# A change to a kernel

A Trainium2 kernel in raw Bass. Each change is traced through the code before it is run; then its result is given, and at the end why.

## The inputs

From the reference program:

~~~python
kernel_name = 'mk_cond_seq_d2_seqx_r4_c2bbf0'
~~~

The reference program's inputs, by name, type and shape:

~~~text
x: float32 [4, 512, 256]
cond_256: float32 [4, 64]
L0_cond_Wd: float32 [128, 256]
L0_cond_bd: float32 [128]
L0_cond_Wu: float32 [256, 128]
L0_cond_bu: float32 [256]
L0_cond_Wdd: float32 [32768, 64]
L0_cond_bdd: float32 [32768]
L0_cond_Wdu: float32 [32768, 64]
L0_cond_bdu: float32 [32768]
L1_cond_attn_gamma_w: float32 [256, 64]
L1_cond_attn_beta_w: float32 [256, 64]
L1_cond_W_q: float32 [256, 256]
L1_cond_W_k: float32 [256, 256]
L1_cond_W_v: float32 [256, 256]
L1_cond_W_o: float32 [256, 256]
L1_cond_attn_alpha_w: float32 [256, 64]
L1_cond_ffn_gamma_w: float32 [256, 64]
L1_cond_ffn_beta_w: float32 [256, 64]
L1_cond_gate_w: float32 [1024, 256]
L1_cond_hidden_w: float32 [1024, 256]
L1_cond_out_w: float32 [256, 1024]
L1_cond_out_b: float32 [256]
L1_cond_ffn_alpha_w: float32 [256, 64]
~~~

## The kernel

This version passes the check below. Parts that the changes do not touch are left out, as marked.

~~~python
import numpy as np
import concourse.bass as bass
from concourse import mybir
from contextlib import ExitStack
F32, F32R, BF16, I32 = mybir.dt.float32, mybir.dt.float32r, mybir.dt.bfloat16, mybir.dt.int32
ALU = mybir.AluOpType
ACT = mybir.ActivationFunctionType
AX_X = mybir.AxisListType.X
P = 128
EPS = 1e-6
DELTA = 0.1
def adapter_block_kernel(nc, x, cond, Wd, bd, Wu, bu, Wdd, bdd, Wdu, bdu, cond_ws, Wq, Wk, Wv, Wo,
                         gate_w, hidden_w, out_w, out_b, out):
    B, L, D = x.shape
    BN = Wd.shape[0]
    HC = cond.shape[1]
    DH = 16
    NH = D // DH
    F = gate_w.shape[0]
    DC = D // P
    FC = F // P
    NT = L // P
    G = NH // 4
    HH = NH // DC
    SCALE = (NH / D) ** 0.5
    assert BN == P and HC == 64 and L == 512 and DC == 2 and NT == 4 and G == 4
    with ExitStack() as ctx:
        def sem(name):
            return ctx.enter_context(nc.semaphore(name))
        end_of = [16512]
        def place(name, shape, dt=F32, at=None):
            size = (2 if dt == BF16 else 4) * int(np.prod(shape[1:]))
            start = end_of[0] if at is None else at
            if at is None:
                end_of[0] = -(-(start + size) // 32) * 32
            assert start + size <= 229344, (name, start + size)
            return nc.alloc_sbuf_tensor_at(name, shape, dt, offset=start)
        ps = ctx.enter_context(nc.psum_tensor("ps", [P, 8, 512], F32))
        dw_scr = nc.dram_tensor("dw_scr", (2, 8, 2, 64, P), F32).ap()
        qk_scr = nc.dram_tensor("qk_scr", (2, 3, D, L), BF16).ap()
# ... lines 41 to 61 left out
        NPR = 3
# ... lines 63 to 65 left out
        Q_PARTS, K_PARTS = (0, 0, 1, 1, 0, 2), (0, 1, 0, 1, 2, 0)
        KMAX, KALL = 6 * DH, 6 * DH + 2
# ... lines 68 to 98 left out
        NST = 4
        dd_in = place("dd_in", [P, NST, 2048])
        qkvo_in = place("qkvo_in", [P, 4, DC, D])
        wo_pad = place("wo_pad", [P, DC, G, 4, 32])
        ddT = place("ddT", [P, 2, 4, 512])
        dw_out = place("dw_out", [P, 2, 4, 512])
        base_in = place("base_in", [P, 512])
        bias_in = place("bias_in", [P, 512])
        cw_in = place("cw_in", [P, 6, 2, HC])
        cwT = place("cwT", [P, 6, P])
        crows = place("crows", [32, P])
        csel = place("csel", [P, 32])
        end_of[0] = max(end_of[0], loop_end)
        groups = ["cond0", "cond1", "condm", "base", "v"]
        late = ["q", "k", "o0", "o1"] + [f"{w}{k}{half}" for w in "gh" for k in range(DC) for half in range(2)]
        late += [f"w{p}" for p in range(FC // 2)]
        loads_of = {"cond0": "cw", "cond1": "cw", "condm": "cond", "base": "base"}
        NCH = 16
        first_group = [-(-c * len(groups) // NCH) for c in range(NCH + 1)]
        dd_loaded = sem("dd_loaded")
        dd_loaded = [dd_loaded] + [sem(f"dd_loaded{i}") for i in range(1, NST)]
        w_loaded = {n: sem(f"w_loaded_{n}") for n in ("cond", "cw", "base", "v", "qko", "gate", "hidden", "outw", "vec")}
        const_ready = sem("const_ready")
        csel_turned, csel_ready = sem("csel_turned"), sem("csel_ready")
        base_summed = sem("base_summed")
        pad_ready = sem("pad_ready")
        ddT_ready = sem("ddT_ready")
        ddT_copied_a = sem("ddT_copied_a")
        ddT_copied_v = sem("ddT_copied_v")
        dw_ready = sem("dw_ready")
        dw_copied = sem("dw_copied")
        dw_stored = [sem("dw_stored0"), sem("dw_stored1")]
        dw_stored_last = sem("dw_stored_last")
        wt_ready = sem("wt_ready")
        late_ready, late_hi, late_read, late_lo = sem("late_ready"), sem("late_hi"), sem("late_read"), sem("late_lo")
        wt_hi = sem("wt_hi")
        wt_copied = sem("wt_copied")
        cwT_copied = sem("cwT_copied")
        def blocks_of(g):
            if g == "cond0":
                return [(cw_in[:, k, :, :].rearrange("p e h -> p (e h)"), k * P) for k in range(4)]
            if g == "cond1":
                return [(cw_in[:, k, :, :].rearrange("p e h -> p (e h)"), (k - 4) * P) for k in range(4, 6)]
            if g == "base":
                return [(base_in[:, i * P:(i + 1) * P], i * P) for i in range(4)]
            if g in "qkv":
                i = "qkv".index(g)
                return [(qkvo_in[:, i, m, k * P:(k + 1) * P], k * D + m * P) for k in range(DC) for m in range(DC)]
            if g[0] == "o":
                return [(wo_pad[:, m, 2 * int(g[1]) + i, :, :].rearrange("p j r -> p (j r)"), i * D + m * P)
                        for i in range(2) for m in range(DC)]
            if g[0] in "gh":
                w, k, half = "gh".index(g[0]), int(g[1]), int(g[2])
                return [(gh_in[:, w, 4 * half + i, k * P:(k + 1) * P], i * P) for i in range(4)]
            p = int(g[1])
            return [(ow_in[:, m, (2 * p + i) * P:(2 * p + i + 1) * P], i * D + m * P)
                    for i in range(2) for m in range(DC)]
        def kept_at(g, part):
            if g in "qk":
                return wqk[:, "qk".index(g), part, :, :].rearrange("p k n -> p (k n)")
            if g[0] == "o":
                i = 2 * int(g[1])
                return wo[:, part, i:i + 2, :].rearrange("p g n -> p (g n)")
            if g[0] in "gh":
                k, half = int(g[1]), int(g[2])
                return (gw if g[0] == "g" else hw)[:, part, k, half * 512:(half + 1) * 512]
            p = int(g[1])
            return ow[:, part, 2 * p:2 * p + 2, :].rearrange("p f n -> p (f n)")
        def load_name(g):
            if g in loads_of:
                return loads_of[g]
            return {"q": "qko", "k": "qko", "v": "v", "o": "qko", "g": "gate", "h": "hidden", "w": "outw"}[g[0]]
        x_loaded, dw_loaded = sem("x_loaded"), sem("dw_loaded")
        parts_stored = [sem("q_stored"), sem("k_stored")]
        stack_loaded = [sem("stack_loaded0"), sem("stack_loaded1")]
        max_loaded = [sem("max_loaded0"), sem("max_loaded1")]
        out_stored, stack_ones, vones, passed_s = sem("out_stored"), sem("stack_ones"), sem("vones"), sem("passed_s")
        xT_ready, down_ready, up_ready, sum_ready = sem("xT_ready"), sem("down_ready"), sem("up_ready"), sem("sum_ready")
        x1_rows, aob_ready = sem("x1_rows"), sem("aob_ready")
        qk_ready, v_ready = [sem("q_ready"), sem("k_ready")], sem("v_ready")
        xr_copied, x_hi, x_lo, adapter_w = sem("xr_copied"), sem("x_hi"), sem("x_lo"), sem("adapter_w")
        down_act, down_hi, down_lo = sem("down_act"), sem("down_hi"), sem("down_lo")
        x1_moved, x1_ready, x1_sq, x1_sqsum = sem("x1_moved"), sem("x1_ready"), sem("x1_sq"), sem("x1_sqsum")
        xn_scaled, xn_ready, xn_hi, xn_lo = sem("xn_scaled"), sem("xn_ready"), sem("xn_hi"), sem("xn_lo")
        qk_b0, qk_r1, qk_b1, qk_b2, v_copied = (sem("qk_b0"), sem("qk_r1"), sem("qk_b1"),
                                                           sem("qk_b2"), sem("v_copied"))
        rroot_step = [sem("x1_rroot"), sem("x2_rroot")]
        max_ready, max_read, neg_hi, neg_rest, neg_lo = (sem("max_ready"), sem("max_read"), sem("neg_hi"), sem("neg_rest"),
                                                         sem("neg_lo"))
        score_ready, exp_done, pv_done = sem("score_ready"), sem("exp_done"), sem("pv_done")
        rden_spread = sem("rden_spread")
        u_copied, den_ready, rden_ready, rec_ready, o_scaled, o_hi, o_lo = (
            sem("u_copied"), sem("den_ready"), sem("rden_ready"), sem("rec_ready"), sem("o_scaled"), sem("o_hi"), sem("o_lo"))
        wo_ready, x2_ready, x2_sq, x2_sum = sem("wo_ready"), sem("x2_ready"), sem("x2_sq"), sem("x2_sum")
        x2_rows, yn_scaled, y_hi, y_lo = sem("x2_rows"), sem("yn_scaled"), sem("y_hi"), sem("y_lo")
        gate_ready, hid_ready, silu_done, act_ready, act_hi, act_lo = (sem("gate_ready"), sem("hid_ready"), sem("silu_done"),
                                                                       sem("act_ready"), sem("act_hi"), sem("act_lo"))
        outc_done, ffn_ready, bias_added, x3_ready, outT_ready, out_copied = (sem("outc_done"), sem("ffn_ready"), sem("bias_added"), sem("x3_ready"),
                                                                   sem("outT_ready"), sem("out_copied"))
        A_GAMMA, A_BETA, A_ALPHA, F_GAMMA, F_BETA, F_ALPHA = range(6)
        def cvec(kind, b, c):
            return conds[:, kind, bass.ds(2 * b + c, 1)]
        LEAD, UNITS, STEPS = 30, 4, 4 * G
        def entries(step):
            units = range(0, LEAD) if step < 0 else range(LEAD + UNITS * step, LEAD + UNITS * step + UNITS)
            found = []
            for m in units:
                if m < NT * NH:
                    found.append(("unit", m))
                if m >= 17 and (m - 17) % 16 == 0 and (m - 17) // 16 < G:
                    found.append(("turn", (m - 17) // 16))
            return found
        number = {}
        for s in range(-1, STEPS):
            for e in entries(s):
                number[e] = len(number)
        NENT = len(number)
        assert NENT == NT * NH + G and NENT % 2 == 0
        NSOME = 2 * FC - 2
        FIRST_SOME = (2, 1, 2)
        cuts = [sum(FIRST_SOME[:i]) for i in range(len(FIRST_SOME))]
        cuts += [sum(FIRST_SOME) + (len(entries(-1)) - sum(FIRST_SOME)) * i // NSOME for i in range(NSOME + 1)]
        NBEF = len(cuts) - 1
        BEFORE = [entries(-1)[cuts[i]:cuts[i + 1]] for i in range(NBEF)]
        RROOT, C38 = 9, 3.0 / 8.0
        AHEAD = 2
        IN_ATT = {4: ["moved", "xT"], 5: ["xcopy"], 6: ["xsplit"], 8: ["down"], 9: ["relu"], 11: ["up"], 12: ["resid"],
                  13: ["squares"], 15: ["sum"], 16: ["rroot"], 18: ["rows"], 19: ["scale"], 20: ["affine"], 21: ["split"],
                  23: ["q"], 24: ["qsplit"], 25: ["k"], 27: ["ksplit"]}
        for g, halves in enumerate(((8, 9, 10, 12, 14), (16, 17, 18, 19, 20), (24, 25, 26, 27, 28))):
            for h, name in zip(halves, ("ucopy", "den", "recip", "rec", "oscale")):
                at = IN_ATT.setdefault(h, [])
                at.insert(1 if at == ["squares"] else 0, f"{name}{g}")
        MID = ["bank_left", "ucopy3", "outp0", "den3", "recip3", "outp1", "rec3", "oscale3", "outp2", "outp3", "va0", "va1",
               "xtwo", "vcopy0", "back_sum", "va2", "va3", "back_rows", "vcopy1", "back_low", "before0", "gate0", "before1",
               "hid0", "before2"]
        for f in range(1, FC):
            MID += [f"gate{f}", f"before{2 * f + 1}", f"hid{f}", f"before{2 * f + 2}"]
        MID += ["ffn_out", "step0", "result", "step1"]
        FRONT = ["xT", "xcopy", "xsplit", "late0", "late1", "late2", "late3", "down", "relu", "late4", "up", "resid", "squares",
                 "late5", "sum", "rroot", "late6", "rows", "scale", "affine", "split", "late7",
                 "q", "qsplit", "k", "ksplit", "va0", "va1", "va2", "va3", "vcopy0", "vcopy1", "late8", "late9", "late10", "late11"]
        TURNED = next(i for i in range(NBEF) if ("turn", 0) in BEFORE[i]) + 1
        FRONT += ["before0", "late12", "before1", "late13", "before2", "late14", "before3", "late15"]
        FRONT += [f"before{i}" for i in range(4, TURNED + 3)] + ["scores0"]
        FRONT += [f"before{i}" for i in range(TURNED + 3, NBEF)] + ["entries0", "scores1", "entries1"]
        def run_stage(n, table, *args):
            name = n.rstrip("0123456789")
            if name in table:
                table[name](*args, *([int(n[len(name):])] if n != name else []))
        def stages(names, front, back, b, more):
            for n in names:
                if more:
                    run_stage(n, front, b + 1, False)
                run_stage(n, back, b)
        def first_front(front):
            for n in FRONT:
                run_stage(n, front, 0, True)
        def dw_part(g, r):
            return dw_scr[r // 2, :, r % 2].rearrange("p (c g j) n -> g p c (j n)", c=4, g=4)[g]
        def adapter_weights(eng, ops, f):
            eng.wait_ge(dw_loaded, 64 * f + 64)
            ops.tensor_tensor(wa[:, 0], dwl[:], base[:], ALU.add).then_inc(adapter_w, 1)
            eng.wait_ge(adapter_w, 3 * f + 1)
            ops.tensor_tensor(dwl[:], dwl[:], base[:], ALU.add).then_inc(adapter_w, 1)
            eng.wait_ge(adapter_w, 3 * f + 2)
            ops.tensor_tensor(wa[:, 1], dwl[:], wa[:, 0], ALU.subtract).then_inc(adapter_w, 1)
        with nc.Block() as block:
            @block.sync
            def _(sp):
                def load_x(f):
                    sp.dma_start(xnat[:], x[bass.ds(f, 1)].rearrange("b (t p) d -> p (b t) d", p=P)).then_inc(x_loaded, 16)
                def load_dw(f):
                    for m in range(2):
                        for e in range(2):
                            src = dw_scr[m, bass.ds(2 * f + e, 1)].rearrange("o c r n -> r (o c) n")
                            dst = dwl[e:P:2, m * D:(m + 1) * D].rearrange("p (c n) -> p c n", c=2)
                            sp.dma_start(dst, src).then_inc(dw_loaded, 16)
                def load(f):
                    sp.wait_ge(xT_ready, 2 * f)
                    sp.sem_inc(passed_s, 1)
                    sp.wait_ge(adapter_w, 3 * f)
                    sp.sem_inc(passed_s, 1)
                    load_x(f)
                    load_dw(f)
                def stack(f, w, half):
                    st, parts = ((qst, Q_PARTS), (kst, K_PARTS))[w]
                    heads = slice(half * HH, half * HH + HH)
                    sp.wait_ge(parts_stored[w], 16 * f + 16)
                    for slot, part in enumerate(parts):
                        src = qk_scr[w, part, half * P:(half + 1) * P].rearrange("(h d) l -> d h l", d=DH)
                        sp.dma_start(st[DH * slot:DH * slot + DH, heads], src).then_inc(stack_loaded[half], 16)
                def stacks(f, first):
                    for w in range(2):
                        sp.wait_ge(qk_b2, 4 * f + 2 * w + 2)
                        sp.dma_start(qk_scr[w].rearrange("t (c p) l -> p t c l", p=P), qks[w][:]).then_inc(parts_stored[w], 16)
                    if not first:
                        sp.wait_ge(score_ready, 64 * f - 32)
                    stack(f, 0, 0)
                    stack(f, 1, 0)
                    if not first:
                        sp.wait_ge(score_ready, 64 * f)
                    stack(f, 0, 1)
                    stack(f, 1, 1)
                def turns(b, found):
                    for kind, g in found:
                        if kind == "turn":
                            sp.wait_ge(neg_lo, G * b + g + 1)
                            for part in range(2):
                                row = KMAX + part
                                sp.dma_start(qst[row:row + 1, 4 * g:4 * g + 4, :], negrow[:, g, part, :]).then_inc(max_loaded[g % 2], 16)
                def body(b, more, load_next):
                    for s in range(AHEAD, STEPS):
                        turns(b, entries(s))
                    if load_next:
                        load(b + 2)
                    if more:
                        stacks(b + 1, False)
                        for s in range(-1, AHEAD):
                            turns(b + 1, entries(s))
                    sp.wait_ge(out_copied, 2 * b + 2)
                    sp.sem_inc(passed_s, 1)
                    sp.dma_start(out[bass.ds(b, 1)].rearrange("b (t p) d -> p (b t) d", p=P), onat[:]).then_inc(out_stored, 16)
                    sp.wait_ge(out_stored, 16 * b + 16)
                    sp.sem_inc(passed_s, 1)
                def chunk(c):
                    if c >= NST:
                        sp.wait_ge(ddT_ready, 4 * (c - NST + 1))
                    if c < NCH // 2:
                        src = Wdd.rearrange("(n d) h -> n (d h)", d=D)[:, c * 2048:(c + 1) * 2048]
                    else:
                        dc, nb = divmod(c - NCH // 2, 4)
                        src = Wdu.rearrange("(dc dp n) h -> dc dp (n h)", dc=DC, n=BN)[dc][:, nb * 2048:(nb + 1) * 2048]
                    sp.dma_start(dd_in[:, c % NST], src).then_inc(dd_loaded[c % NST], 16)
                chunk(0)
                chunk(1)
                sp.wait_ge(const_ready, 1)
                for e in range(2):
                    sp.dma_start(crows[e:2 * B:2, e * HC:(e + 1) * HC], cond).then_inc(w_loaded["cond"], 16)
                chunk(2)
                for k, w in enumerate(cond_ws):
                    sp.dma_start(cw_in[:, k], w.rearrange("(e p) h -> p e h", p=P)).then_inc(w_loaded["cw"], 16)
                sp.dma_start(base_in[:, 0:D], Wd).then_inc(w_loaded["base"], 16)
                sp.dma_start(base_in[:, D:512], Wu.rearrange("(c p) n -> p c n", p=P)).then_inc(w_loaded["base"], 16)
                sp.dma_start(bias_in[:, 0:D], bdd.rearrange("(n d) -> n d", d=D)).then_inc(w_loaded["base"], 16)
                sp.dma_start(bias_in[:, D:512], bdu.rearrange("(c p n) -> p c n", p=P, n=BN)).then_inc(w_loaded["base"], 16)
                chunk(3)
                sp.dma_start(qkvo_in[:, 2], Wv.rearrange("(m p) k -> p m k", p=P)).then_inc(w_loaded["v"], 16)
                sp.dma_start(bdc[:], bd.rearrange("(p o) -> p o", o=1)).then_inc(w_loaded["vec"], 16)
                for c in range(DC):
                    for to, vec in ((buc, bu), (obc, out_b)):
                        src = vec[c * P:(c + 1) * P].rearrange("(p o) -> p o", o=1)
                        sp.dma_start(to[:, c:c + 1], src).then_inc(w_loaded["vec"], 16)
                for c in range(4, NCH):
                    chunk(c)
                load_x(0)
                for i, w in ((0, Wq), (1, Wk), (3, Wo)):
                    sp.dma_start(qkvo_in[:, i], w.rearrange("(m p) k -> p m k", p=P)).then_inc(w_loaded["qko"], 16)
                sp.wait_ge(dw_copied, NCH)
                for g in range(4):
                    sp.dma_start(dw_part(g, 3), dw_out[32 * g:32 * g + 8, 1]).then_inc(dw_stored_last, 16)
                sp.wait_ge(dw_stored[0], 128)
                sp.wait_ge(dw_stored[1], 64)
                sp.wait_ge(dw_stored_last, 64)
                load_dw(0)
                for row in (KMAX, KMAX + 1):
                    sp.dma_start(kst[row:row + 1, :, :], ones_bf[0:64, :]).then_inc(stack_ones, 16)
                sp.wait_ge(stack_ones, 32)
                sp.dma_start(gh_in[:, 0], gate_w.rearrange("(f p) k -> p f k", p=P)).then_inc(w_loaded["gate"], 16)
                sp.dma_start(gh_in[:, 1], hidden_w.rearrange("(f p) k -> p f k", p=P)).then_inc(w_loaded["hidden"], 16)
                sp.dma_start(ow_in[:], out_w.rearrange("(m p) f -> p m f", p=P)).then_inc(w_loaded["outw"], 16)
                stacks(0, True)
                load(1)
                for s in range(-1, AHEAD):
# ... lines 373 to 378 left out
            def _(pe):
                def dd_transposes(c):
                    pe.wait_ge(dd_loaded[c % NST], 16 * (c // NST + 1))
                    for t in range(4):
                        if c >= 1:
                            pe.wait_ge(ddT_copied_v if t < 2 else ddT_copied_a, 2 * (c - 1) + t % 2 + 1)
                        for i in range(4):
                            j = 4 * t + i
                            mm = pe.transpose(ps[:, t, i * P:(i + 1) * P], dd_in[:, c % NST, j * P:(j + 1) * P], ident[:])
                        mm.then_inc(ddT_ready, 1)
# ... lines 389 to 439 left out
                def s_xT(f, first):
                    pe.wait_ge(x_loaded, 16 * f + 16)
                    for c in range(DC):
                        for t in range(NT):
                            mm = pe.transpose(ps[:, 2 + c, t * P:(t + 1) * P], xnat[:, t, c * P:(c + 1) * P], ident[:])
                        mm.then_inc(xT_ready, 1)
                def s_down(f, first):
                    pe.wait_ge(adapter_w, 3 * f + 3)
                    pe.wait_ge(x_hi, f + 1)
                    for c in range(DC):
                        for pw in range(2):
                            pe.matmul(ps[:, 2, :], wa[:, pw, c * P:(c + 1) * P], xs[:, 0, c, :],
                                      start=(c == 0 and pw == 0), stop=False)
                    pe.wait_ge(x_lo, f + 1)
                    for c in range(DC):
                        mm = pe.matmul(ps[:, 2, :], wa[:, 0, c * P:(c + 1) * P], xs[:, 1, c, :], start=False, stop=(c == DC - 1))
                    mm.then_inc(down_ready, 1)
                def s_up(f, first):
                    pe.wait_ge(down_hi, f + 1)
                    for m in range(DC):
                        for pw in range(2):
                            pe.matmul(ps[:, 2 + m, :], wa[:, pw, D + m * P:D + (m + 1) * P], dns[:, 0, :], start=(pw == 0), stop=False)
                    pe.wait_ge(down_lo, f + 1)
                    for m in range(DC):
                        pe.matmul(ps[:, 2 + m, :], wa[:, 0, D + m * P:D + (m + 1) * P], dns[:, 1, :],
                                  start=False, stop=True).then_inc(up_ready, 1)
                def square_sums(bank, sq, added, b, ready):
                    pe.wait_ge(added, b + 1)
                    for t in range(NT):
                        mm = pe.matmul(ps[:, bank, t:t + 1], sq[:, 0, t * P:(t + 1) * P], ones[:], start=True, stop=True)
                    mm.then_inc(ready, 1)
                def root_rows(bank, n, ready):
                    for t in range(NT):
                        mm = pe.transpose(ps[:, bank, t * P:(t + 1) * P], rst[:, n, 1, t:t + 1].broadcast_to([P, P]), ident[:])
                    mm.then_inc(ready, 1)
                def s_sum(f, first):
                    square_sums(2, xn, x1_sqsum, f, sum_ready)
                def s_rows(f, first):
                    pe.wait_ge(rroot_step[0], RROOT * f + RROOT)
                    root_rows(3, 0, x1_rows)
                def qk(w, f, first):
                    if w == 1 and not first:
                        pe.wait_ge(max_read, NENT * f)
                    for m in range(DC):
                        bank = 2 * (1 - w) + m
                        for c in range(DC):
                            if w == 0 and m == 0:
                                pe.wait_ge(xn_hi, DC * f + c + 1)
                            for pw in range(2):
                                pe.matmul(ps[:, bank, :], wqk[:, w, pw, c, m * P:(m + 1) * P], xs[:, 0, c, :],
                                          start=(c == 0 and pw == 0), stop=False)
                        for c in range(DC):
                            if w == 0 and m == 0:
                                pe.wait_ge(xn_lo, DC * f + c + 1)
                            mm = pe.matmul(ps[:, bank, :], wqk[:, w, 0, c, m * P:(m + 1) * P], xs[:, 1, c, :],
                                           start=False, stop=(c == DC - 1))
                        mm.then_inc(qk_ready[w], 1)
                def s_va(f, first, i):
                    if i == 0:
                        pe.wait_ge(xn_ready, DC * f + DC)
                    for c in range(DC):
                        mm = pe.matmul(ps[:, 4 + i // 2, (i % 2) * D:(i % 2 + 1) * D], xn[:, c, i * P:(i + 1) * P], wv[:, c, :],
                                       start=(c == 0), stop=(c == DC - 1))
                    if i % 2:
                        mm.then_inc(v_ready, 1)
                def maxima(b, entry):
                    kind, m = entry
                    e = number[entry]
                    bank = e % 2
                    if e >= 2:
                        pe.wait_ge(max_read, NENT * b + e - 1)
                    if kind == "turn":
                        pe.wait_ge(max_read, NENT * b + number[("unit", 16 * m + 15)] + 1)
                        pe.transpose(ps[0:16, bank, 0:P], negmax[:, 4 * m:4 * m + 4, :].rearrange("p h t -> p (h t)"),
                                     ident[:]).then_inc(max_ready, 1)
                        return
                    h, t = divmod(m, NT)
                    if h % HH == 0 and t == 0:
                        pe.wait_ge(stack_loaded[h // HH], 192 * b + 192)
                    pe.matmul(ps[:, bank, :], qst[0:KMAX, h, t * P:(t + 1) * P], kst[0:KMAX, h, :],
                              start=True, stop=True).then_inc(max_ready, 1)
                def s_before(f, first, i):
                    for entry in BEFORE[i]:
                        maxima(f, entry)
                def score(b, s, j):
                    g, kt = divmod(s, 4)
                    if kt == 0 and j == 0:
                        pe.wait_ge(max_loaded[g % 2], 64 * b + 32 * (g // 2) + 32)
                    t = 4 * s + j
                    if t >= 2:
                        pe.wait_ge(exp_done, 64 * b + t - 1)
                    pe.matmul(ps[:, 4 + t % 2, :], kst[0:KALL, 4 * g + j, kt * P:(kt + 1) * P], qst[0:KALL, 4 * g + j, :],
                              start=True, stop=True).then_inc(score_ready, 1)
                def values(b, s):
                    g, kt = divmod(s, 4)
                    pe.wait_ge(exp_done, 64 * b + 4 * s + 4)
                    if kt == 0 and g >= 1:
                        pe.wait_ge(u_copied, G * b + g)
                    for j in range(4):
                        mm = pe.matmul(ps[32 * j:32 * j + 32, 7, :], vaug[:, kt, 4 * g + j, :], probs[:, s % NPR, j, :],
                                       start=(kt == 0), stop=(kt == 3), skip_group_check=True)
                    mm.then_inc(pv_done, 1)
                def s_den(b, g):
                    pe.wait_ge(u_copied, G * b + g + 1)
                    if g >= 1:
                        pe.wait_ge(o_scaled, G * b + g)
                    for t in range(NT):
                        mm = pe.transpose(ps[:, 6, t * P:(t + 1) * P], u[:, t * P:(t + 1) * P], ident[:])
                    mm.then_inc(den_ready, 1)
                def s_rec(b, g):
                    pe.wait_ge(rden_spread, G * b + g + 1)
                    for t in range(NT):
                        mm = pe.transpose(ps[:, 6, t * P:(t + 1) * P], rden_rows[:, t, :, :].rearrange("p j r -> p (j r)"), ident[:])
                    mm.then_inc(rec_ready, 1)
                def s_outp(b, g):
                    pe.wait_ge(o_hi, G * b + g + 1)
                    if g == G - 1:
                        for m in range(DC):
                            for pw, pd in ((0, 0), (1, 0), (0, 1)):
                                if m == 0 and pd == 1:
                                    pe.wait_ge(o_lo, G * b + g + 1)
                                mm = pe.matmul(ps[:, 2 + m, :], wo[:, pw, g, m * P:(m + 1) * P], os_[:, pd, g, :],
                                               start=False, stop=(pd == 1))
                            mm.then_inc(wo_ready, 1)
                        return
                    for m in range(DC):
                        for pw in range(2):
                            pe.matmul(ps[:, 2 + m, :], wo[:, pw, g, m * P:(m + 1) * P], os_[:, 0, g, :],
                                      start=(g == 0 and pw == 0), stop=False)
                    pe.wait_ge(o_lo, G * b + g + 1)
                    for m in range(DC):
                        mm = pe.matmul(ps[:, 2 + m, :], wo[:, 0, g, m * P:(m + 1) * P], os_[:, 1, g, :],
                                       start=False, stop=False)
                def s_back_sum(b):
                    pe.wait_ge(x2_sq, DC * b + DC)
                    for t in range(NT):
                        for c in range(DC):
                            mm = pe.matmul(ps[:, 6, t:t + 1], yn[:, c, t * P:(t + 1) * P], ones[:], start=(c == 0), stop=(c == DC - 1))
                    mm.then_inc(x2_sum, 1)
                def s_back_rows(b):
                    pe.wait_ge(rroot_step[1], RROOT * b + RROOT)
                    root_rows(7, 1, x2_rows)
                def out_chunk(b, f):
                    pe.wait_ge(act_hi, FC * b + f + 1)
                    for m in range(DC):
                        for pw in range(2):
                            pe.matmul(ps[:, 6 + m, :], ow[:, pw, f, m * P:(m + 1) * P], acts[:, 0, f % 2, :],
                                      start=(f == 0 and pw == 0), stop=False)
                    pe.wait_ge(act_lo, FC * b + f + 1)
                    for m in range(DC):
                        mm = pe.matmul(ps[:, 6 + m, :], ow[:, 0, f, m * P:(m + 1) * P], acts[:, 1, f % 2, :],
                                       start=False, stop=(f == FC - 1))
                        if f == FC - 1:
                            mm.then_inc(ffn_ready, 1)
                    if f < FC - 1:
                        mm.then_inc(outc_done, 1)
                def ffn_in(b, f, w, bank, ready, read):
                    if f >= 1:
                        pe.wait_ge(read, FC * b + f)
                    for c in range(DC):
                        if f == 0:
                            pe.wait_ge(y_hi, DC * b + c + 1)
                        for pw in range(2):
                            pe.matmul(ps[:, bank, :], w[:, pw, c, f * P:(f + 1) * P], ys[:, 0, c, :],
                                      start=(c == 0 and pw == 0), stop=False)
                    for c in range(DC):
                        if f == 0:
                            pe.wait_ge(y_lo, DC * b + c + 1)
                        mm = pe.matmul(ps[:, bank, :], w[:, 0, c, f * P:(f + 1) * P], ys[:, 1, c, :],
                                       start=False, stop=(c == DC - 1))
                    mm.then_inc(ready, 1)
                def s_gate(b, f):
                    ffn_in(b, f, gw, 4, gate_ready, silu_done)
                def s_hid(b, f):
                    ffn_in(b, f, hw, 5, hid_ready, act_ready)
                    if f >= 1:
                        out_chunk(b, f - 1)
                def s_result(b):
                    pe.wait_ge(x3_ready, DC * b + DC)
                    for t in range(NT):
                        for c in range(DC):
                            mm = pe.transpose(ps[:, 2 + t // 2, (t % 2) * D + c * P:(t % 2) * D + (c + 1) * P],
                                              xb[:, c, t * P:(t + 1) * P], ident[:])
                        if t % 2:
                            mm.then_inc(outT_ready, 1)
                def step(b, s, at_half=lambda h: None, found=None):
                    found = entries(s) if found is None else found
                    for j in range(4):
                        score(b, s, j)
                        for entry in found[j:j + 1] if j < 3 else found[3:]:
                            maxima(b, entry)
                        if j == 1 and s >= 1:
                            values(b, s - 1)
                        if j % 2:
                            at_half(2 * s + j // 2)
                front = {"bank_left": lambda f, first: pe.wait_ge(qk_r1, 4 * f + 2),
                         "late": s_late, "xT": s_xT, "down": s_down, "up": s_up, "sum": s_sum, "rows": s_rows,
                         "q": lambda f, first: qk(0, f, first), "k": lambda f, first: qk(1, f, first), "va": s_va, "before": s_before,
                         "step": lambda f, first, s: step(f, s), "scores": lambda f, first, s: step(f, s, found=()),
                         "entries": lambda f, first, s: [maxima(f, entry) for entry in entries(s)]}
                back = {"den": s_den, "rec": s_rec, "outp": s_outp, "back_sum": s_back_sum, "back_rows": s_back_rows,
                        "gate": s_gate, "hid": s_hid, "ffn_out": lambda b: out_chunk(b, FC - 1), "result": s_result}
                def body(b, more):
                    for s in range(AHEAD, STEPS):
                        step(b, s, lambda h: stages(IN_ATT.get(h, ()), front, back, b, more))
                    values(b, STEPS - 1)
                    stages(MID, front, back, b, more)
                    pe.wait_ge(out_copied, 2 * b + 2)
                first_front(front)
                pe.wait_ge(late_lo, len(late))
                with pe.Fori(0, B - 1) as b:
                    body(b, True)
                body(B - 1, False)
            @block.scalar
            def _(sc):
                for c in range(NCH + 1):
                    if c < NCH:
                        if c >= 2:
                            sc.wait_ge(dw_ready, c - 1)
                        for t in (2, 3):
                            sc.wait_ge(ddT_ready, 4 * c + t + 1)
                            nc.scalar.copy(ddT[:, c % 2, t, :], ps[:, t, :]).then_inc(ddT_copied_a, 1)
                    if c >= 1:
                        sc.wait_ge(dw_ready, c)
                        if c > 8:
                            sc.wait_ge(dw_stored[(c - 1) // 4 % 2], 64)
                        nc.scalar.mul(dw_out[:, (c - 1) // 4 % 2, (c - 1) % 4, :], ps[:, 4 + (c - 1) % 2, :], DELTA).then_inc(dw_copied, 1)
                def s_late(f, first, i):
                    sc.wait_ge(late_ready, i + 1)
                    nc.scalar.copy(kept_at(late[i], 0), ps[:, 6 + i % 2, :]).then_inc(late_hi, 1)
                    if i >= 2:
                        sc.wait_ge(late_lo, i - 1)
                    nc.scalar.copy(late_f[:, i % 2, :], ps[:, 6 + i % 2, :]).then_inc(late_read, 1)
                def squares(sq, x_, made, b, ready):
                    for c in range(DC):
                        sc.wait_ge(made, DC * b + c + 1)
                        nc.scalar.activation(sq[:, c, :], x_[:, c, :], ACT.Square).then_inc(ready, 1)
                def s_back_rows(b):
                    for c in range(DC):
                        sc.wait_ge(yn_scaled, DC * b + c + 1)
                        nc.scalar.activation(ys[:, 0, c, :], yn[:, c, :], ACT.Identity, bias=cvec(F_BETA, b, c)).then_inc(y_hi, 1)
                def exps(b, s, j):
                    t = 4 * s + j
                    sc.wait_ge(score_ready, 64 * b + t + 1)
                    if j == 0 and s >= NPR:
                        sc.wait_ge(pv_done, STEPS * b + s - NPR + 1)
                    nc.scalar.activation(probs[:, s % NPR, j, :], ps[:, 4 + t % 2, :], ACT.Exp, scale=SCALE).then_inc(exp_done, 1)
                def u_copy(b, g):
                    sc.wait_ge(pv_done, STEPS * b + 4 * g + 4)
                    if g >= 1:
                        sc.wait_ge(o_lo, G * b + g)
                    nc.scalar.copy(u[:], ps[:, 7, :]).then_inc(u_copied, 1)
                def s_gate(b, f):
                    sc.wait_ge(gate_ready, FC * b + f + 1)
                    if f >= 1:
                        sc.wait_ge(act_ready, FC * b + f)
                    nc.scalar.activation(sg[:], ps[:, 4, :], ACT.Silu).then_inc(silu_done, 1)
                def s_hid(b, f):
                    if f == 1:
                        sc.wait_ge(yn_scaled, DC * b + DC)
                        sc.wait_ge(aob_ready, 1 + DC)
                        for c in range(DC):
                            nc.scalar.activation(xb[:, c, :], xb[:, c, :], ACT.Identity, bias=aob[:, bass.ds(b, 1), c]).then_inc(bias_added, 1)
                def s_xcopy(f, first):
                    for c in range(DC):
                        sc.wait_ge(xT_ready, DC * f + c + 1)
                        nc.scalar.copy(xr[:, c, :], ps[:, 2 + c, :]).then_inc(xr_copied, 1)
                def s_relu(f, first):
                    sc.wait_ge(down_ready, f + 1)
                    nc.scalar.activation(dn[:], ps[:, 2, :], ACT.Relu, bias=bdc[:, 0:1]).then_inc(down_act, 1)
                def s_moved(b):
                    nc.scalar.copy(xb[:], xr[:]).then_inc(x1_moved, 1)
                    sc.wait_ge(x1_moved, b + 1)
                def s_result(b):
                    for i in range(2):
                        sc.wait_ge(outT_ready, 2 * b + i + 1)
                        nc.scalar.copy(onat[:, 2 * i:2 * i + 2, :].rearrange("p t d -> p (t d)"), ps[:, 2 + i, :]).then_inc(out_copied, 1)
                def step(b, s, at_half=lambda h: None):
                    for j in range(4):
                        exps(b, s, j)
                        if j == 2 and s == 4:
                            u_copy(b, 0)
                        if j % 2:
                            at_half(2 * s + j // 2)
                front = {"late": s_late, "xcopy": s_xcopy, "relu": s_relu, "squares": lambda f, first: squares(xn, xr, x1_ready, f, x1_sq),
                         "step": lambda f, first, s: step(f, s), "scores": lambda f, first, s: step(f, s)}
                back = {"moved": s_moved, "xtwo": lambda b: squares(yn, xb, x2_ready, b, x2_sq),
                        "gate": s_gate, "hid": s_hid, "result": s_result,
                        "back_rows": s_back_rows, "ucopy": lambda b, g: u_copy(b, g) if g == G - 1 else None}
                def body(b, more):
                    for s in range(AHEAD, STEPS):
                        step(b, s, lambda h: stages(IN_ATT.get(h, ()), front, back, b, more))
                    stages(MID, front, back, b, more)
                first_front(front)
                with sc.Fori(0, B - 1) as b:
                    body(b, True)
                body(B - 1, False)
            @block.vector
            def _(dve):
                def copy_weights(i):
                    g, bank = groups[i], 6 + i % 2
                    dve.wait_ge(wt_ready, i + 1)
                    if g == "cond0":
                        nc.vector.tensor_copy(cwT[:, 0:4, :].rearrange("p k n -> p (k n)"), ps[:, bank, :]).then_inc(cwT_copied, 1)
                        dve.wait_ge(cwT_copied, 1)
                        nc.vector.engine_nop().then_inc(wt_copied, 1)
                    elif g == "cond1":
                        nc.vector.tensor_copy(cwT[:, 4:6, :].rearrange("p k n -> p (k n)"), ps[:, bank, 0:2 * P]).then_inc(cwT_copied, 1)
                        dve.wait_ge(cwT_copied, 2)
                        nc.vector.engine_nop().then_inc(wt_copied, 1)
                    elif g == "condm":
                        src = ps[:, bank, 0:192].rearrange("p (k n) -> p k n", k=6)[:, :, 0:8]
                        nc.vector.tensor_copy(conds[:], src).then_inc(wt_copied, 1)
                    elif g == "base":
                        nc.vector.tensor_copy(base[:], ps[:, bank, :]).then_inc(wt_copied, 1)
                    elif g == "v":
                        nc.vector.tensor_copy(wv[:].rearrange("p k n -> p (k n)"), ps[:, bank, :]).then_inc(wt_copied, 1)
                    else:
                        nc.vector.tensor_copy(kept_at(g, 0), ps[:, bank, :]).then_inc(wt_hi, 1)
                        his[0] += 1
                        dve.wait_ge(wt_hi, his[0])
                        nc.vector.tensor_tensor(kept_at(g, 1), ps[:, bank, :], kept_at(g, 0), ALU.subtract).then_inc(wt_copied, 1)
                his = [0]
                dve.wait_ge(csel_turned, 1)
                nc.vector.tensor_copy(csel[:], ps[:, 4, 0:32]).then_inc(csel_ready, 1)
                for c in range(NCH):
                    if c >= 2:
# ... lines 767 to 773 left out
                def s_xsplit(f, first):
                    dve.wait_ge(xr_copied, DC * f + DC)
                    nc.vector.tensor_copy(xs[:, 0], xr[:]).then_inc(x_hi, 1)
                    if first:
                        dve.wait_ge(x_hi, f + 1)
                        nc.vector.tensor_tensor(xs[:, 1], xr[:], xs[:, 0], ALU.subtract).then_inc(x_lo, 1)
                        adapter_weights(dve, nc.vector, f)
                def s_relu(f, first):
                    if first:
                        dve.wait_ge(down_ready, f + 1)
                        nc.vector.memset(vaug[:, :, :, DH:32], 1.0).then_inc(vones, 1)
                    dve.wait_ge(down_act, f + 1)
                    nc.vector.tensor_copy(dns[:, 0], dn[:]).then_inc(down_hi, 1)
                    if first:
                        dve.wait_ge(down_hi, f + 1)
                        nc.vector.tensor_tensor(dns[:, 1], dn[:], dns[:, 0], ALU.subtract).then_inc(down_lo, 1)
                def s_resid(f, first):
                    for m in range(DC):
                        dve.wait_ge(up_ready, DC * f + m + 1)
                        nc.vector.scalar_tensor_tensor(xr[:, m, :], ps[:, 2 + m, :], buc[:, m:m + 1], xr[:, m, :],
                                                       ALU.add, ALU.add).then_inc(x1_ready, 1)
# ... lines 795 to 811 left out
                def scale_rows(y, x_, bank, rows, scaled, b):
                    dve.wait_ge(rows, b + 1)
                    for c in range(DC):
                        nc.vector.scalar_tensor_tensor(y[:, c, :], x_[:, c, :], C38, ps[:, bank, :], ALU.mult, ALU.mult).then_inc(scaled, 1)
                def split(y, yh, ready, hi, b, lo=None):
                    for c in range(DC):
                        dve.wait_ge(ready, DC * b + c + 1)
                        nc.vector.tensor_copy(yh[:, 0, c, :], y[:, c, :]).then_inc(hi, 1)
                        if lo is not None:
                            dve.wait_ge(hi, DC * b + c + 1)
                            nc.vector.tensor_tensor(yh[:, 1, c, :], y[:, c, :], yh[:, 0, c, :], ALU.subtract).then_inc(lo, 1)
# ... lines 823 to 836 left out
                def s_vcopy(f, first, i):
                    dve.wait_ge(v_ready, 2 * f + i + 1)
                    nc.vector.tensor_copy(vaug[:, 2 * i:2 * i + 2, :, 0:DH],
                                          ps[:, 4 + i, :].rearrange("p (t h d) -> p t h d", t=2, h=NH)).then_inc(v_copied, 1)
                def maxima(b, entry):
                    kind, m = entry
                    e = number[entry]
                    bank = e % 2
                    dve.wait_ge(max_ready, NENT * b + e + 1)
                    if kind == "unit":
                        h, t = divmod(m, NT)
                        nc.vector.tensor_reduce(negmax[:, h, t:t + 1], ps[:, bank, :], AX_X, ALU.max, negate=True).then_inc(max_read, 1)
                        return
                    nc.vector.tensor_copy(negrow[:, m, 0, :], ps[0:16, bank, 0:P]).then_inc(neg_hi, 1)
                    dve.wait_ge(neg_hi, G * b + m + 1)
                    if m >= 1:
                        dve.wait_ge(neg_lo, G * b + m)
                    nc.vector.tensor_tensor(negrest[:], ps[0:16, bank, 0:P], negrow[:, m, 0, :], ALU.subtract).then_inc(max_read, 1)
                    dve.wait_ge(max_read, NENT * b + e + 1)
                    nc.vector.tensor_copy(negrow[:, m, 1, :], negrest[:]).then_inc(neg_lo, 1)
                def s_before(f, first, i):
                    for entry in BEFORE[i]:
                        maxima(f, entry)
                def s_recip(b, g):
                    dve.wait_ge(den_ready, G * b + g + 1)
                    src = ps[:, 6, :].rearrange("p (t j r) -> p t j r", t=NT, j=4)[:, :, :, DH]
                    nc.vector.reciprocal(rden[:], src).then_inc(rden_ready, 1)
                    dve.wait_ge(rden_ready, G * b + g + 1)
                    nc.vector.tensor_copy(rden_rows[:], rden[:].unsqueeze(3).broadcast_to([P, NT, 4, 32])).then_inc(rden_spread, 1)
                def s_oscale(b, g):
                    dve.wait_ge(rec_ready, G * b + g + 1)
                    nc.vector.tensor_tensor(u[:], u[:], ps[:, 6, :], ALU.mult).then_inc(o_scaled, 1)
                    dve.wait_ge(o_scaled, G * b + g + 1)
                    nc.vector.tensor_copy(os_[:, 0, g, :], u[:]).then_inc(o_hi, 1)
                    if g == G - 1:
                        dve.wait_ge(o_hi, G * b + g + 1)
                        nc.vector.tensor_tensor(os_[:, 1, g, :], u[:], os_[:, 0, g, :], ALU.subtract).then_inc(o_lo, 1)
                def s_xtwo(b):
                    for m in range(DC):
                        dve.wait_ge(wo_ready, DC * b + m + 1)
                        if m == 0:
                            dve.wait_ge(x1_moved, b + 1)
                        nc.vector.scalar_tensor_tensor(xb[:, m, :], ps[:, 2 + m, :], cvec(A_ALPHA, b, m), xb[:, m, :],
                                                       ALU.mult, ALU.add).then_inc(x2_ready, 1)
                def s_back_rows(b):
                    dve.wait_ge(x2_ready, DC * b + DC)
                    dve.wait_ge(x2_rows, b + 1)
                    for c in range(DC):
                        nc.vector.scalar_tensor_tensor(yn[:, c, :], xb[:, c, :], gamma38[:, bass.ds(2 * b + c, 1)], ps[:, 7, :],
                                                       ALU.mult, ALU.mult).then_inc(yn_scaled, 1)
                def s_back_low(b):
                    for c in range(DC):
                        dve.wait_ge(y_hi, DC * b + c + 1)
                        nc.vector.scalar_tensor_tensor(ys[:, 1, c, :], yn[:, c, :], cvec(F_BETA, b, c), ys[:, 0, c, :],
                                                       ALU.add, ALU.subtract).then_inc(y_lo, 1)
                def s_ucopy(b, g):
                    if g in (0, G - 1):
                        return
                    dve.wait_ge(pv_done, STEPS * b + 4 * g + 4)
                    dve.wait_ge(o_lo, G * b + g)
                    nc.vector.tensor_copy(u[:], ps[:, 7, :]).then_inc(u_copied, 1)
                def s_affine(f, first):
                    for c in range(DC):
                        dve.wait_ge(xn_scaled, DC * f + c + 1)
                        nc.vector.tensor_scalar(xn[:, c, :], xn[:, c, :], cvec(A_GAMMA, f, c), cvec(A_BETA, f, c),
                                                ALU.mult, ALU.add).then_inc(xn_ready, 1)
                def s_hid(b, f):
                    dve.wait_ge(hid_ready, FC * b + f + 1)
                    dve.wait_ge(silu_done, FC * b + f + 1)
                    if f >= 2:
                        dve.wait_ge(outc_done, (FC - 1) * b + f - 1)
                    nc.vector.tensor_tensor(act[:, f % 2, :], ps[:, 5, :], sg[:], ALU.mult).then_inc(act_ready, 1)
                    dve.wait_ge(act_ready, FC * b + f + 1)
                    nc.vector.tensor_copy(acts[:, 0, f % 2, :], act[:, f % 2, :]).then_inc(act_hi, 1)
                def s_ffn_out(b):
                    for m in range(DC):
                        dve.wait_ge(ffn_ready, DC * b + m + 1)
                        dve.wait_ge(bias_added, DC * b + m + 1)
                        nc.vector.scalar_tensor_tensor(xb[:, m, :], ps[:, 6 + m, :], cvec(F_ALPHA, b, m), xb[:, m, :],
                                                       ALU.mult, ALU.add).then_inc(x3_ready, 1)
                def step(b, s, at_half=lambda h: None):
                    found = entries(s)
                    for half, some in enumerate((found[:2], found[2:])):
                        for entry in some:
                            maxima(b, entry)
                        at_half(2 * s + half)
# ... lines 923 to 928 left out
                back = {"ucopy": s_ucopy, "recip": s_recip, "oscale": s_oscale, "xtwo": s_xtwo, "back_sum": lambda b: rroot(1, b, 6, x2_sum),
                        "back_rows": s_back_rows, "back_low": s_back_low, "hid": s_hid, "ffn_out": s_ffn_out}
                def body(b, more):
                    for s in range(AHEAD, STEPS):
                        step(b, s, lambda h: stages(IN_ATT.get(h, ()), front, back, b, more))
                    stages(MID, front, back, b, more)
                nc.vector.tensor_scalar(gamma38[:], conds[:, F_GAMMA, :], C38, None, ALU.mult).then_inc(aob_ready, 1)
                for c in range(DC):
# ... lines 937 to 943 left out
            def _(pool):
# ... lines 945 to 965 left out
                def s_late(f, first, i):
                    pool.wait_ge(late_hi, i + 1)
                    pool.wait_ge(late_read, i + 1)
                    nc.gpsimd.tensor_tensor(kept_at(late[i], 1), late_f[:, i % 2, :], kept_at(late[i], 0), ALU.subtract).then_inc(late_lo, 1)
                def s_xT(f, first):
                    if first:
                        return
                    adapter_weights(pool, nc.gpsimd, f)
                def low(y, yh, hi, lo, n, b):
                    for c in range(n):
                        pool.wait_ge(hi, n * b + c + 1)
                        nc.gpsimd.tensor_tensor(yh[:, 1, c, :], y[:, c, :], yh[:, 0, c, :], ALU.subtract).then_inc(lo, 1)
                def s_xsplit(f, first):
                    if first:
                        return
                    pool.wait_ge(x_hi, f + 1)
                    nc.gpsimd.tensor_tensor(xs[:, 1], xr[:], xs[:, 0], ALU.subtract).then_inc(x_lo, 1)
                def s_relu(f, first):
                    if first:
                        return
                    pool.wait_ge(down_hi, f + 1)
                    nc.gpsimd.tensor_tensor(dns[:, 1], dn[:], dns[:, 0], ALU.subtract).then_inc(down_lo, 1)
                def s_squares(f, first):
                    pool.wait_ge(x1_sq, DC * f + DC)
                    nc.gpsimd.tensor_tensor(xn[:, 0, :], xn[:, 0, :], xn[:, 1, :], ALU.add).then_inc(x1_sqsum, 1)
                def s_oscale(b, g):
                    if g == G - 1:
                        return
                    pool.wait_ge(o_hi, G * b + g + 1)
                    nc.gpsimd.tensor_tensor(os_[:, 1, g, :], u[:], os_[:, 0, g, :], ALU.subtract).then_inc(o_lo, 1)
                def s_hid(b, f):
                    pool.wait_ge(act_hi, FC * b + f + 1)
                    nc.gpsimd.tensor_tensor(acts[:, 1, f % 2, :], act[:, f % 2, :], acts[:, 0, f % 2, :],
                                            ALU.subtract).then_inc(act_lo, 1)
# ... lines 1000 to 1002 left out
                def body(b, more):
                    for h in range(2 * AHEAD, 2 * STEPS):
                        stages(IN_ATT.get(h, ()), front, back, b, more)
                    stages(MID, front, back, b, more)
                first_front(front)
                with pool.Fori(0, B - 1) as b:
                    body(b, True)
                body(B - 1, False)
_CONDS = ["L1_cond_attn_gamma_w", "L1_cond_attn_beta_w", "L1_cond_attn_alpha_w",
          "L1_cond_ffn_gamma_w", "L1_cond_ffn_beta_w", "L1_cond_ffn_alpha_w"]
_FIRST = ["x", "cond_256", "L0_cond_Wd", "L0_cond_bd", "L0_cond_Wu", "L0_cond_bu", "L0_cond_Wdd", "L0_cond_bdd",
          "L0_cond_Wdu", "L0_cond_bdu"]
_LAST = ["L1_cond_W_q", "L1_cond_W_k", "L1_cond_W_v", "L1_cond_W_o", "L1_cond_gate_w", "L1_cond_hidden_w",
         "L1_cond_out_w", "L1_cond_out_b"]
def kernel(**inputs):
# ... lines 1018 to 1021 left out
    def given(name):
        a = np.ascontiguousarray(inputs[name])
        arrays[f"in_{name}"] = a
        return nc.dram_tensor(f"in_{name}", a.shape, mybir.dt.from_np(a.dtype), kind="ExternalInput").ap()
# ... lines 1026 to 1028 left out
    out = nc.dram_tensor("out", inputs["x"].shape, F32, kind="ExternalOutput").ap()
# ... lines 1030 to 1033 left out
~~~

## The check

Each version is built for the chip and then run in the instruction-level simulator with its race detector on. The run must end, and the outputs must be finite and agree with the reference within bounds. A version can fail by a data race, a semaphore race, a deadlock, NaN or inf, wrong values, a read of memory that it has not written, or a refusal by the build. The simulator fills memory that was never written with NaN and refuses most reads of bytes that still belong to an earlier tile.

## Change 1, to the kernel above

~~~diff
--- before.py
+++ after.py
@@ -234,7 +234,7 @@
                "hid0", "before2"]
         for f in range(1, FC):
             MID += [f"gate{f}", f"before{2 * f + 1}", f"hid{f}", f"before{2 * f + 2}"]
-        MID += ["ffn_out", "step0", "result", "step1"]
+        MID += ["ffn_out", "scores0", "result", "step1", "entries0"]
         FRONT = ["xT", "xcopy", "xsplit", "late0", "late1", "late2", "late3", "down", "relu", "late4", "up", "resid", "squares",
                  "late5", "sum", "rroot", "late6", "rows", "scale", "affine", "split", "late7",
                  "q", "qsplit", "k", "ksplit", "va0", "va1", "va2", "va3", "vcopy0", "vcopy1", "late8", "late9", "late10", "late11"]
~~~

### Trace

1. The diff has one hunk, in the tail of `MID`. `"step0"` becomes `"scores0"`, and `"entries0"` is appended after `"step1"`. It touches the order of scores (PSUM banks 4 and 5, `score_ready`, `exp_done`) and of maxima (banks 0 and 1, `max_ready`, `max_read`, `negmax`, `negrow`, `neg_lo`). No buffer, shape or allocation changes.

2. How the names resolve. `run_stage` strips the digits, so `"scores0"` calls `table["scores"]` with 0. On PE this is `step(f, s, found=())`, and `"entries"` is `[maxima(f, entry) for entry in entries(s)]`. ACT has `"scores"` as `step(f, s)` and no `"entries"`, which is skipped. The DVE front table is left out. GpSimd's front table is left out, and its printed functions touch no maxima. In `stages`, the front functions run with `b + 1` only when `more` is true, so the new names act first in the loop trip b=0, for image b'=1.

3. Numbers of the entries. `LEAD, UNITS` are 30 and 4. NH is 16 (256/16) and NT is 4, so units run 0 to 63. `entries(-1)` covers m=0..29, with turn 0 at m=17: 31 entries, numbers 0 to 30. `entries(0)` covers m=30..33, with turn 1 at m=33: numbers 31 to 35. `entries(1)` covers m=34..37: numbers 36 to 39. NENT is 68, which matches `NT * NH + G`.

4. Does `scores0` itself start? `score(1, 0, 0)` waits `max_loaded[0]` for 64+32 = 96. Turn 0 lies in `BEFORE`, all of whose stages precede `ffn_out`, and sync issues its two DMAs under `turns(b + 1, entries(-1))` after `neg_lo`. Image 0 supplied 64 through groups 0 and 2, and turn 0 adds 32. The wait can be met. Scores t=0..3 use banks 4 and 5, as `step0` did, and t=2, 3 wait on `exp_done`. ACT runs four matching exps. This part is sound.

5. Does `result` still get what it needs? It waits `x3_ready` at DC*b+2, given by DVE's `s_ffn_out`, which depends on `ffn_ready` and `bias_added`. Neither refers to the maxima. It closes: the transposes into banks 2 and 3 proceed.

6. Now `step1` on PE, ahead of `entries0`. `found` is `entries(1)`. At j=0, `score(1, 1, 0)` is t=4 and waits `exp_done` 64+3, which ACT's scores0 supplies. Next comes `maxima(1, ("unit", 34))` with e=36: `if e >= 2: pe.wait_ge(max_read, NENT * b + e - 1)`, which is 68+35 = 103.

7. What can `max_read` hold there? The printed increments are one per entry in DVE's `maxima`, each after `dve.wait_ge(max_ready, NENT * b + e + 1)`. `max_ready` rises only in PE's `maxima`. PE has issued all 68 entries of image 0 and the 31 of `entries(-1)` for image 1, so `max_ready` is at most 99. Hence the largest e that DVE can pass for image 1 is 30, and `max_read` reaches at most 99.

8. Could the missing four come from another place? Entries 31 to 35 would carry the count to 104, but their matmuls and the transpose sit in `entries0`, behind this wait in PE's own program. The unseen DVE table cannot help: whichever order it takes, each of its reductions first waits for `max_ready` above 99. So PE waits for 103 with the count at 99, and nothing that can still run supplies the difference.

9. The contrast with `FRONT` checks the reading. There the order is `scores0`, `entries0`, `scores1`, `entries1`: entry 31 needs 30 reads and 31 have been made, and entry 36 needs 35 after numbers 31 to 35 have run. The counting waits hold only when entries go in number order, and the new `MID` breaks it.

10. What else stalls. DVE's next maximum waits for a `max_ready` of 100 or more. ACT stops at the next score that PE never sends. Sync waits for turn 1's `neg_lo`, at G*1+2 = 6, which cannot come either. No wrong value or unordered write appears earlier in the moved code, since scores and result stand where they stood.

11. Weighing. The stall is certain on every schedule in the first loop trip: PE waits on reads of entries that it has itself placed later. The forecast is a deadlock.

Verdict before the run: it deadlocks (chance of passing: 2 in 100).

### Result

The version deadlocked.

~~~text
DeadlockException: Deadlock detected!
simulate(): machine quiescent with 11 timeline(s) still parked — deadlock:
  Core 0: DVE waits for PE, PE waits for DVE.
  The program has branches, so an instruction said to be still to come may never run.
  Core 0: DVE is stuck at I-4474 (TensorReduce, kernel.py:848): max_ready (Sem177) is 99 and must be >= 105. PE I-1187 (Matmult, kernel.py:519) adds 1 on each pass of its loop, and PE is stuck in that loop at I-2170; 95 more instructions would add to it.
  Core 0: PE is stuck at I-2170 (Matmult, kernel.py:519): max_read (Sem178) is 99 and must be >= 103. DVE I-3848 (TensorReduce, kernel.py:848) adds 1 on each pass of its loop, and DVE is stuck in that loop at I-4474; 95 more instructions would add to it.
  Core 0: PL is stuck at I-4813 (TensorTensor, kernel.py:982): x_hi (Sem156) is 2 and must be >= 3. DVE I-3876 (TensorCopy, kernel.py:776) adds 1 on each pass of its loop, and DVE is stuck in that loop at I-4474.
  Core 0: SP i
~~~

## Trying a fix

Steps 6 to 8 found this: PE lacks 103 on `max_read`, which stands at 99. DVE's 105 on `max_ready` is 68+36+1, also entry 36. The message is cut at "SP i". The repair runs `entries0` after `result` but before `step1`; `FRONT` already keeps number order.

~~~diff
--- before.py
+++ after.py
@@ -235,5 +235,5 @@
         for f in range(1, FC):
             MID += [f"gate{f}", f"before{2 * f + 1}", f"hid{f}", f"before{2 * f + 2}"]
-        MID += ["ffn_out", "scores0", "result", "step1", "entries0"]
+        MID += ["ffn_out", "scores0", "result", "entries0", "step1"]
         FRONT = ["xT", "xcopy", "xsplit", "late0", "late1", "late2", "late3", "down", "relu", "late4", "up", "resid", "squares",
                  "late5", "sum", "rroot", "late6", "rows", "scale", "affine", "split", "late7",
~~~

Entry 31 needs 98 reads of `max_read` and 99 can be made; entries 31 to 35 then let entry 36 reach its 103. Scores keep their order, and `result` uses banks 2 and 3, apart from the maxima in 0 and 1. The remaining risk is DVE's left-out table: it likely maps `entries` to the same maxima and skips `scores`, as `FRONT` needs, and DVE's wait for entry 36 fits that. No space or count changes, so a pass is expected. Chance of passing: 94 in 100.

The patched version passed the check.

The patched version passed, so the five entries now come before entry 36 on both engines; it was not run on a chip. The patch cures the cycle and keeps `scores0` apart, with `entries0` still behind `result`. It gives up placing `entries0` behind `step1`. The forecast guessed at DVE's left-out table; the pass fits that guess but does not print the table. `FRONT` needs no mending.

## Why change 1 failed

The deciding rule, that a count wait needs enough increments that can be issued without passing that wait, comes from the code and the message. Before the change `"step0"` stood ahead of `"step1"` in `MID`, so each engine met the entries in number order. A chip should hang as well: the Trainium skill on debugging hangs names an unsatisfiable set of semaphore waits as a usual cause (not run).

The trace in hindsight. The forecast of a deadlock was right, and steps 6 to 8 decided it.

As a claim about deadlock alone, step 9 overstates with "hold only when entries go in number order". If both engines swapped two neighbours, 32 before 31, entry 32 would ask for 31 reads and 0 to 30 would have given 31, so that wait would be met. A jump over two or more entries, here five, is what cannot be met. That swap would still not be safe: DVE's read of 32 would already give the 32 reads that entry 33 asks for, so entry 33 could overwrite bank 1 before DVE has read entry 31 from it. So number order matters there as step 9 says.

Step 8 left the DVE order open because its table is left out. The message settles it: DVE too was at entry 36, ahead of the five that `entries0` holds.

To carry over. When a stage list that several engines walk is reordered, and its waits count entries by a fixed number, recompute the wait of every entry that now has other entries ahead of it, or the same ones in another order, moved or not, against the increments that can be issued ahead of it on each engine, and check that the count still covers the read that the wait is there to protect.
